# A change to a kernel

A Trainium2 kernel in raw Bass. Each change is traced through the code before it is run; then its result is given, and at the end why.

## The inputs

From the reference program:

~~~python
kernel_name = 'mk_adj_ffn_d4_adj_256_16a8cf'
~~~

The reference program's inputs, by name, type and shape:

~~~text
x: float32 [2708, 256]
adj: float32 [2708, 2708]
L0_gnn_W: float32 [256, 512]
L0_ffn_router_w: float32 [32, 256]
L0_ffn_router_b: float32 [32]
L0_ffn_W1: float32 [32, 256, 64]
L0_ffn_b1: float32 [32, 64]
L0_ffn_W2: float32 [32, 64, 256]
L0_ffn_b2: float32 [32, 256]
L1_gnn_W1: float32 [256, 256]
L1_gnn_b1: float32 [256]
L1_gnn_W2: float32 [256, 256]
L1_gnn_b2: float32 [256]
L1_gnn_W3: float32 [256, 256]
L1_gnn_b3: float32 [256]
L1_gnn_g1: float32 [256]
L1_gnn_be1: float32 [256]
L1_gnn_g2: float32 [256]
L1_gnn_be2: float32 [256]
L1_gnn_g3: float32 [256]
L1_gnn_be3: float32 [256]
L1_ffn_gate_w: float32 [256, 8]
L1_ffn_gate_b: float32 [8]
L1_ffn_W1: float32 [8, 256, 512]
L1_ffn_b1: float32 [8, 512]
L1_ffn_W2: float32 [8, 512, 256]
L1_ffn_b2: float32 [8, 256]
L2_gnn_W_proj: float32 [256, 256]
L2_gnn_b_proj: float32 [256]
L2_gnn_W_gcn: float32 [256, 256]
L2_gnn_b_gcn: float32 [256]
L2_ffn_Wg: float32 [256, 8]
L2_ffn_bg: float32 [8]
L2_ffn_bias: float32 [8]
L2_ffn_W1: float32 [8, 256, 512]
L2_ffn_b1: float32 [8, 512]
L2_ffn_W2: float32 [8, 512, 256]
L2_ffn_b2: float32 [8, 256]
L3_gnn_Wm: float32 [256, 256]
L3_gnn_al: float32 [64]
L3_gnn_ar: float32 [64]
L3_ffn_sW1: float32 [256, 256]
L3_ffn_sb1: float32 [256]
L3_ffn_sW2: float32 [256, 128]
L3_ffn_sb2: float32 [128]
L3_ffn_sW3: float32 [128, 256]
L3_ffn_sb3: float32 [256]
L3_ffn_eW1: float32 [4, 256, 128]
L3_ffn_eb1: float32 [4, 128]
L3_ffn_eW2: float32 [4, 128, 64]
L3_ffn_eb2: float32 [4, 64]
L3_ffn_eW3: float32 [4, 64, 256]
L3_ffn_eb3: float32 [4, 256]
L3_ffn_gW: float32 [256, 4]
L3_ffn_gb: float32 [4]
~~~

## The kernel

This version passes the check below. Parts that the changes do not touch are left out, as marked.

~~~python
from contextlib import ExitStack
import numpy as np
import concourse.bass as bass
from concourse import mybir
F32 = mybir.dt.float32
F16 = mybir.dt.float16
ALU = mybir.AluOpType
ACT = mybir.ActivationFunctionType
AX = mybir.AxisListType
N = 2708
D = 256
P = 128
# ... lines 13 to 21 left out
PR = KT // 2
# ... lines 23 to 56 left out
HS = D + 2
def build(nc, io):
    ctx = ExitStack()
    with ctx:
# ... lines 61 to 71 left out
        nrow = X2[:, :].rearrange("p (t d) -> p t d", t=KT)
# ... lines 73 to 75 left out
        HAh = R2[:, 0:KT * HS // 2].bitcast(F16).rearrange("p (k d) -> p k d", d=HS)
# ... lines 77 to 136 left out
        dinv = sb("dinv", [P, KT])
# ... lines 138 to 148 left out
        ps = ctx.enter_context(nc.psum_tensor("ps", [P, 8, 512], F32))
# ... lines 150 to 172 left out
        hh = work(2560, 512, F16).rearrange("p (u t n) -> p u t n", u=2, t=4)
# ... lines 174 to 198 left out
            def wait(self, eng, n, count):
                if count > 0:
                    eng.wait_ge(self[n], self.base[n] + count)
# ... lines 202 to 237 left out
        def const_first(v):
            v.memset(eps[:, :], LN_EPS).then_inc(LC["v"], 1)
            v.memset(mhalf[:, :], -0.5).then_inc(LC["v"], 1)
            v.memset(HAh[:, :, D:D + 1], 1.0).then_inc(LC["v"], 1)
# ... lines 242 to 262 left out
        class Weights:
# ... lines 264 to 276 left out
            def act(self, act, first=0, last=None):
                for b in range(first, self.n if last is None else last):
                    m = self.base + b
                    act.wait_ge(WS[f"ld{m % 4}"], 16 * (m // 4) + 16)
                    act.activation(self.hi[:, self.at(b)], wstage[:, m % 4, 0:self.width], ACT.Copy).then_inc(WS["hi"], 1)
# ... lines 282 to 299 left out
        def root_act(act, q, n, s):
            k = ac.inc(act.activation(nrt[:, 5, q:q + n], mvt[:, q:q + n, 1], ACT.Ln, bias=eps[:, 0:1]))
            act.wait_ge(ac.sem, k)
            act.activation(nrt[:, 0, q:q + n], nrt[:, 5, q:q + n], ACT.Exp, scale=-0.5).then_inc(s["le"], 1)
# ... lines 304 to 311 left out
            k = dv.inc(v.scalar_tensor_tensor(nrt[:, 2, q:q + n], nrt[:, 1, q:q + n], -0.5, r, ALU.mult, ALU.mult))
            v.wait_ge(dv.sem, k)
            op = v.scalar_tensor_tensor(nrt[:, 3, q:q + n], nrt[:, 2, q:q + n], 1.5, r, ALU.add, ALU.mult)
            if not last:
                return op
            v.wait_ge(dv.sem, dv.inc(op))
            return v.scalar_tensor_tensor(nrt[:, 4, q:q + n], mvt[:, q:q + n, 0], -1.0, nrt[:, 3, q:q + n],
                                          ALU.mult, ALU.mult)
        def normal(act, out, src, q):
            return act.activation(out, src, ACT.Identity, bias=nrt[:, 4, q:q + 1], scale=nrt[:, 3, q:q + 1])
        def wait_all(v):
            v.wait_ge(dv.sem, dv.n)
        xtp = xt[:, :, :, :].rearrange("p (u h) q c -> p u h q c", u=2)
        def pair(i):
            return slice(2 * i, 2 * i + 2)
        def bank2(b):
            return ps[:, b, :].rearrange("p (a d) -> p a d", a=2)
        def low_half(v, s, j, b):
            s.wait(v, "xh", j + 1)
            v.tensor_tensor(xtp[:, j % 2, 1, :, :], ps[:, b, :].rearrange("p (q c) -> p q c", q=4), xtp[:, j % 2, 0, :, :],
                            ALU.subtract).then_inc(s["xl"], 1)
        def aggregates(v, s, i, k):
            v.wait_ge(dv.sem, k)
            aggregate(v, 2 * (i % 3))
            aggregate(v, 2 * (i % 3) + 1).then_inc(s["ag"], 1)
        def scales(v, s, j):
            s.wait(v, "le", j + 1)
            newton(v, 2 * (j % 3), 2).then_inc(s["rs"], 1)
        def normals(act, s, j):
            s.wait(act, "rs", j + 1)
            s.wait(act, "t", j - 1)
            for a in range(2):
                op = normal(act, yln[:, 2 * (j % 2) + a, :], x[:, 2 * j + a, :], 2 * (j % 3) + a)
            op.then_inc(s["y"], 1)
        def turns(pe, s, j, b):
            s.wait(pe, "y", j + 1)
            s.wait(pe, "xl", j - 1)
            for a in range(2):
                for f in range(FT):
                    mm = pe.transpose(ps[:, b, (2 * a + f) * P:(2 * a + f + 1) * P],
                                      yln[:, 2 * (j % 2) + a, f * P:(f + 1) * P], ident[:, :])
            mm.then_inc(s["t"], 1)
        def high_half(act, s, j, b):
            s.wait(act, "t", j + 1)
            s.wait(act, "mm", j - 1)
            act.activation(xtp[:, j % 2, 0, :, :], ps[:, b, :].rearrange("p (q c) -> p q c", q=4), ACT.Copy)\
               .then_inc(s["xh"], 1)
        class S0:
            def __init__(self):
                self.st = Stage("seq", tx=PR, xe=PR, ag=PR, le=PR, rs=PR, y=PR, t=PR, xh=PR, xl=PR, mm=PR, xa=PR,
                                hh=PR, hl=PR)
                self.done = [self.st.end("hl")]
            def pe(self, pe):
                s = self.st
                w = [z[:, 0:4 * D].rearrange("p (s f d) -> p f s d", s=2, f=FT) for z in (WH, WLo)]
                pe.wait_ge(LC["id"], 16)
                def turn_in(j):
                    for c, (a, b) in enumerate(XCH):
                        if j == a:
                            pe.wait_ge(LC[f"x{c}"], 16)
                    s.wait(pe, "xe", j - 1)
                    for a in range(2):
                        for f in range(FT):
                            q = 2 * a + f
                            mm = pe.transpose(ps[:, 2 + j % 2, q * P:(q + 1) * P],
                                              xT[:, f, (2 * j + a) * P:(2 * j + a + 1) * P], ident[:, :])
                    mm.then_inc(s["tx"], 1)
                def linear(j):
                    if j == 0:
                        after(pe, W[0])
                    s.wait(pe, "xl", j + 1)
                    s.wait(pe, "xa", j - 1)
                    s.wait(pe, "hl", j - 1)
                    for a in range(2):
                        out = ps[:, 4 + 2 * (j % 2) + a, :].rearrange("p (s d) -> p s d", s=2)
                        for f in range(FT):
                            mm = mm3(pe, out, xtp[:, j % 2, 0, 2 * a + f, :], xtp[:, j % 2, 1, 2 * a + f, :],
                                     w[0][:, f], w[1][:, f], start=f == 0, stop=f == FT - 1)
                    mm.then_inc(s["mm"], 1)
                turn_in(0)
# ... lines 392 to 409 stand in the diff
                        W[0].act(act)
# ... lines 411 to 423 stand in the diff
                s = self.st
                const_first(v)
                for i in range(PR + 5):
                    k = None
                    j = i - 5
                    if 0 <= j < PR:
                        b = 4 + 2 * (j % 2)
                        s.wait(v, "hh", j + 1)
                        v.tensor_tensor(x[:, pair(j), :], x[:, pair(j), :], ps[:, b:b + 2, 0:D], ALU.add).then_inc(s["xa"], 1)
                        v.tensor_tensor(HAl[:, pair(j), :], ps[:, b:b + 2, D:2 * D], HAh[:, pair(j), 0:D], ALU.subtract)\
                         .then_inc(s["hl"], 1)
                    if i < PR:
                        s.wait(v, "xe", i + 1)
                        for a in range(2):
                            k = stats(v, x[:, 2 * i + a, :], 2 * (i % 3) + a)
                    if 0 <= i - 3 < PR:
                        low_half(v, s, i - 3, (i - 3) % 2)
                    if i < PR:
                        aggregates(v, s, i, k)
                    if 0 <= i - 1 < PR:
                        scales(v, s, i - 1)
        class C0:
            def __init__(self, experts, route):
                n = 16 * (KT // 4)
                self.st = Stage("seq", g0=n + 16, g1=n + 16, g2=n, g3=n, ta=PR, ag=PR, le=PR, rs=PR, y=PR, t=PR, xh=PR, xl=PR,
                                mm=PR, nn=PR, hh=PR, hl=PR)
                self.experts, self.route = experts, route
                self.done = [self.st.end("hl")]
            def pool(self, pool):
                s = self.st
                after(pool, self.route, self.experts, W[1])
                for t in range(KT):
                    if t >= 4:
                        s.wait(pool, "ta", (t - 4) // 2 + 1)
                    pool.indirect_dma_start(yg1[:, t % 4, :], None, ys_dram[0:TILES[E0] * P, :],
                                            bass.IndirectOffsetOnAxis(ap=posu[:, 0, t:t + 1], axis=0)).then_inc(s[f"g{t % 4}"], 16)
            def pe(self, pe):
                s = self.st
                after(pe, self.experts, W[1])
                a0, n0 = _ROWS["L1_b1"]
# ... lines 464 to 469 stand in the diff
                            mm3(pe, out, xtp[:, j % 2, 0, 2 * a + f, :], xtp[:, j % 2, 1, 2 * a + f, :],
                                WH[:, f * D:(f + 1) * D], WLo[:, f * D:(f + 1) * D], start=f == 0)
                        pe.matmul(out, ones16[:, 0:P], rowh[:, a0:a0 + n0], start=False, stop=False)
# ... lines 473 to 501 stand in the diff
                    for t in (2 * i, 2 * i + 1):
                        v.wait_ge(s[f"g{t % 4}"], s.at(f"g{t % 4}") + 16 * (t // 4) + 16)
                    t, u = 2 * i, 2 * i % 4
                    if i < PR - 1:
                        op = v.scalar_tensor_tensor(x[:, pair(i), :], yg1[:, u:u + 2, :], 0.0, x[:, pair(i), :], ALU.max, ALU.add)
                    else:
                        v.scalar_tensor_tensor(x[:, t, :], yg1[:, u, :], 0.0, x[:, t, :], ALU.max, ALU.add)
                        op = v.scalar_tensor_tensor(x[0:LAST, t + 1, :], yg1[0:LAST, u + 1, :], 0.0, x[0:LAST, t + 1, :],
                                                    ALU.max, ALU.add)
                    op.then_inc(s["ta"], 1)
                for i in range(PR + 5):
                    j = i - 5
                    if 0 <= j < PR:
                        s.wait(v, "hh", j + 1)
                        for a in range(2):
                            t = 2 * j + a
                            op = v.scalar_tensor_tensor(HAl[:, t, :], ps[:, 4 + j % 2, a * D:(a + 1) * D], dinv[:, t:t + 1],
                                                        HAh[:, t, 0:D], ALU.mult, ALU.subtract)
                        op.then_inc(s["hl"], 1)
                    if i < PR:
                        take(i)
                    if 0 <= i - 3 < PR:
                        low_half(v, s, i - 3, 2 + (i - 3) % 2)
                    if i < PR:
                        s.wait(v, "ta", i + 1)
                        for a in range(2):
                            k = stats(v, x[:, 2 * i + a, :], 2 * (i % 3) + a)
                    if i < PR:
                        aggregates(v, s, i, k)
                    if 0 <= i - 1 < PR:
                        scales(v, s, i - 1)
        def expert_rows(sp, s):
            src = ys_dram[0:2 * NP, :].rearrange("(a t p) n -> p a t n", a=2, p=P)
            for t in range(KT):
                if t >= 4:
                    s.wait(sp, "ta", (t - 4) // 2 + 1)
                sp.dma_start(yg2[:, t % 4, :, :], src[:, :, t, :]).then_inc(s[f"d{t % 4}"], 16)
        def take_two(v, s, i):
            for t in (2 * i, 2 * i + 1):
                v.wait_ge(s[f"d{t % 4}"], s.at(f"d{t % 4}") + 16 * (t // 4) + 16)
                m = LAST if t == KT - 1 else P
                k = dv.inc(v.scalar_tensor_tensor(x[0:m, t, :], yg2[0:m, t % 4, 0, :], sm[0:m, 0, t, :], x[0:m, t, :],
                                                  ALU.mult, ALU.add))
            v.wait_ge(dv.sem, k)
            for t in (2 * i, 2 * i + 1):
                m = LAST if t == KT - 1 else P
                op = v.scalar_tensor_tensor(x[0:m, t, :], yg2[0:m, t % 4, 1, :], sm[0:m, 1, t, :], x[0:m, t, :],
                                            ALU.mult, ALU.add)
            op.then_inc(s["ta"], 1)
        class C1:
            GR = -(-PR // 2)
            xg4 = XX[:, 0:2048].bitcast(F16).rearrange("p (u h f t c) -> p u h f t c", u=2, h=2, f=FT, t=4)
            th = XX[:, 2048:3072].rearrange("p (m n) -> p m n", m=FT)
            h2 = XX[:, 3072:5120].bitcast(F16).rearrange("p (u h m t c) -> p u h m t c", u=2, h=2, m=FT, t=4)
            def __init__(self, experts, before):
                n = 16 * (KT // 4)
                self.st = Stage("seq", d0=n + 16, d1=n + 16, d2=n, d3=n, ta=PR, ag=PR, le=PR, rs=PR, y=PR, t=PR, xh=PR, xl=PR,
                                fm=self.GR, th=self.GR, h2h=self.GR, h2l=self.GR, mm=PR, hh=PR, hl=PR)
                self.experts, self.before = experts, before
                self.done = [self.st.end("hl")]
            def tiles(self, g):
                return 4 if 4 * g + 4 <= KT else KT - 4 * g
            def sp(self, sp):
                after(sp, self.experts, W[2], *self.before)
                expert_rows(sp, self.st)
            def pool(self, pool):
                s = self.st
                after(pool, *self.before)
                for i in range(PR):
                    s.wait(pool, "ag", i + 1)
                    root_pool(pool, 2 * (i % 3), 2, s)
            def pe(self, pe):
                s = self.st
                after(pe, self.experts, W[2], *self.before)
                def project(g):
                    n = self.tiles(g)
                    s.wait(pe, "xl", min(2 * g + 2, PR))
                    s.wait(pe, "th", g)
                    for m in range(FT):
                        out = ps[:, 4 + m, 0:n * P].rearrange("p (t c) -> p t c", c=P)
                        for f in range(FT):
                            w = f * D + m * P
                            mm = mm3(pe, out, WH[:, w:w + P], WLo[:, w:w + P], self.xg4[:, g % 2, 0, f, 0:n, :],
                                     self.xg4[:, g % 2, 1, f, 0:n, :], start=f == 0, stop=f == FT - 1)
                    mm.then_inc(s["fm"], 1)
                def linear(j):
                    g = j // 2
                    s.wait(pe, "h2l", g + 1)
                    s.wait(pe, "hl", j - 1)
                    for a in range(2):
                        t = 2 * (j % 2) + a
                        for f in range(FT):
                            w = 2 * D + f * D
                            mm = mm3(pe, ps[:, 6 + j % 2, a * D:(a + 1) * D], self.h2[:, g % 2, 0, f, t, :],
                                     self.h2[:, g % 2, 1, f, t, :], WH[:, w:w + D], WLo[:, w:w + D],
# ... lines 597 to 616 stand in the diff
                        s.wait(act, "t", j + 1)
                        s.wait(act, "fm", g - 1)
                        out = self.xg4[:, g % 2, 0, :, 2 * (j % 2):2 * (j % 2) + 2, :].rearrange("p f a c -> p a f c")
                        act.activation(out, ps[:, 2 + j % 2, :].rearrange("p (a f c) -> p a f c", a=2, f=FT), ACT.Copy)\
                           .then_inc(s["xh"], 1)
                    j = i - 4
                    if 0 <= j < PR and (j % 2 == 1 or j == PR - 1):
                        g = j // 2
                        n = self.tiles(g)
                        s.wait(act, "fm", g + 1)
                        s.wait(act, "h2l", g)
                        for m in range(FT):
                            op = act.activation(self.th[:, m, 0:n * P], ps[:, 4 + m, 0:n * P], ACT.Tanh,
                                                bias=cols[:, b0 + m:b0 + m + 1])
                        op.then_inc(s["th"], 1)
                        s.wait(act, "th", g + 1)
# ... lines 633 to 642 stand in the diff
                for i in range(PR + 10):
                    j = i - 9
                    if 0 <= j < PR:
                        s.wait(v, "hh", j + 1)
                        v.tensor_tensor(HAl[:, pair(j), :], bank2(6 + j % 2), HAh[:, pair(j), 0:D], ALU.subtract)\
                         .then_inc(s["hl"], 1)
                    if i < PR:
                        take_two(v, s, i)
                    j = i - 3
                    if 0 <= j < PR:
                        g = j // 2
                        s.wait(v, "xh", j + 1)
                        ts = slice(2 * (j % 2), 2 * (j % 2) + 2)
                        hi, lo = (self.xg4[:, g % 2, h, :, ts, :].rearrange("p f a c -> p a f c") for h in range(2))
                        v.tensor_tensor(lo, ps[:, 2 + j % 2, :].rearrange("p (a f c) -> p a f c", a=2, f=FT), hi, ALU.subtract)\
                         .then_inc(s["xl"], 1)
                    if i < PR:
                        s.wait(v, "ta", i + 1)
                        for a in range(2):
                            k = stats(v, x[:, 2 * i + a, :], 2 * (i % 3) + a)
                    if i < PR:
                        aggregates(v, s, i, k)
                    if 0 <= i - 1 < PR:
                        scales(v, s, i - 1)
                    j = i - 5
                    if 0 <= j < PR and (j % 2 == 1 or j == PR - 1):
                        g = j // 2
                        n = self.tiles(g)
                        s.wait(v, "h2h", g + 1)
                        v.tensor_tensor(self.h2[:, g % 2, 1, :, 0:n, :], self.th[:, :, 0:n * P].rearrange("p m (t c) -> p m t c", c=P),
                                        self.h2[:, g % 2, 0, :, 0:n, :], ALU.subtract).then_inc(s["h2l"], 1)
        class C2:
            def __init__(self, experts):
                n = 16 * (KT // 4)
                self.st = Stage("seq", d0=n + 16, d1=n + 16, d2=n, d3=n, ta=PR, ag=PR, le=PR, rs=PR, y=PR, t=PR, xh=PR, xl=PR,
                                tx=PR, xe=PR, pz=2)
                self.experts = experts
                self.done = [self.st.end("xl"), self.st.end("xe"), self.st.end("pz")]
            def sp(self, sp):
                after(sp, self.experts, W[3])
                expert_rows(sp, self.st)
            def pe(self, pe):
                s = self.st
                after(pe, self.experts)
                for i in range(PR + 2):
                    j = i - 1
                    if 0 <= j < PR:
                        s.wait(pe, "ta", j + 1)
                        s.wait(pe, "xe", j - 1)
                        for a in range(2):
                            for f in range(FT):
                                q = 2 * a + f
                                mm = pe.transpose(ps[:, j % 2, q * P:(q + 1) * P], x[:, 2 * j + a, f * P:(f + 1) * P],
                                                  ident[:, :])
                        mm.then_inc(s["tx"], 1)
                        turns(pe, s, j, 2 + j % 2)
            def columns(self, dst, j):
                return dst[:, :, 2 * j * P:2 * (j + 1) * P].rearrange("p f (a c) -> p a f c", a=2)
            def tile(self, b):
                return ps[:, b, :].rearrange("p (a f c) -> p a f c", a=2, f=FT)
            def act(self, act):
                s = self.st
                after(act, self.experts)
                for i in range(PR + 3):
                    if i < PR:
                        s.wait(act, "ag", i + 1)
                        root_act(act, 2 * (i % 3), 2, s)
                    if 0 <= i - 1 < PR:
                        normals(act, s, i - 1)
                    j = i - 2
                    if 0 <= j < PR:
                        s.wait(act, "tx", j + 1)
                        act.activation(self.columns(xT, j), self.tile(j % 2), ACT.Copy).then_inc(s["xe"], 1)
                        s.wait(act, "t", j + 1)
                        act.activation(self.columns(XH, j), self.tile(2 + j % 2), ACT.Copy).then_inc(s["xh"], 1)
            def dve(self, v):
                s = self.st
                after(v, self.experts)
                for i in range(PR + 3):
                    if i < PR:
# ... lines 723 to 742 left out
        class Rows:
# ... lines 744 to 767 left out
            def high(self, act, s, t, turned):
                s.wait(act, "rs", t + 1)
                act.activation(yln[:, t % 4, :], x[:, t, :], ACT.Identity, bias=nrt[:, 4, t % 4:t % 4 + 1],
                               scale=nrt[:, 3, t % 4:t % 4 + 1]).then_inc(s["y"], 1)
# ... lines 772 to 775 left out
                act.activation(row[:, t % 3, 0:D], yln[:, t % 4, :], ACT.Copy).then_inc(s["rh"], 1)
# ... lines 777 to 779 left out
            def away(self, act, s, t, turned):
                s.wait(act, "t", turned + t + 1)
                s.wait(act, "lg", t - 3)
                act.activation(xt[:, t % 4, :, :].rearrange("p q c -> p (q c)"), ps[:, 2 + t % 2, 0:D].bitcast(F16), ACT.Copy)\
                   .then_inc(s["xv"], 1)
                act.dma_start(xrows[t * P:(t + 1) * P, :], row[:, t % 3, :]).then_inc(s[f"sr{t % 3}"], 16)
        def statistics(v, s, t, q):
            k = stats(v, x[:, t, :], q)
            v.wait_ge(dv.sem, k)
            aggregate(v, q).then_inc(s["ag"], 1)
# ... lines 790 to 793 left out
        class P0:
            def __init__(self, flow):
                self.rows = Rows(E0, 4 * D, ["router_b"])
                self.st = Stage("seq", **{f"d{4 + u}": 16 * len(range(u, KT, 3)) for u in range(3)},
                                **{f"w{u}": 16 * len(range(u, KT, 4)) for u in range(4)},
                                hi=KT, lo=KT, used=KT, ev=KT, ag=KT, le=KT, t=KT, zp=1, **Rows.totals())
# ... lines 800 to 817 left out
            def pe(self, pe):
                s, rows = self.st, self.rows
                for t in range(KT):
# ... lines 821 to 824 left out
                    for k in range(KT):
# ... lines 826 to 831 left out
                        mm = three(pe, out, pr, k, HAh, HAl, D + 1, k == 0, k == KT - 1)
# ... lines 833 to 836 left out
            def act(self, act):
                s, rows = self.st, self.rows
                def split(t):
# ... lines 840 to 845 left out
                    act.activation(pslot(t % 4)[:, 0], aslot(4 + t % 3), ACT.Copy).then_inc(s["hi"], 1)
                for t in range(3):
                    split(t)
                for t in range(KT + 2):
                    if 0 <= t - 2 < KT:
                        rows.away(act, s, t - 2, 0)
                    if 0 <= t - 1 < KT:
                        s.wait(act, "ag", t)
                        root_act(act, (t - 1) % 4, 1, s)
# ... lines 855 to 887 left out
        class P1:
            def __init__(self, flow, free, kept):
                self.rows = Rows(E1, 6 * D, ["gate_b"])
                T3 = 3 * KT
                self.st = Stage("seq", **{f"d{u}": 16 * T3 // 6 for u in range(6)}, d6=16 * KT, cb=KT,
                                used=T3, e1=T3, ev=T3, ag=T3 + KT, le=T3 + KT, ny=2 * KT, xh=2 * KT, xl=2 * KT, mm=2 * KT,
                                hh=2 * KT, hl=2 * KT, t=T3, dg=14, gm=4, gb=4, **Rows.totals())
                self.flow, self.free, self.kept = flow, free, kept
                self.H = [(HAh, HAl), (HBh, HBl), (HAh, HAl)]
# ... lines 897 to 909 left out
            def pe(self, pe):
# ... lines 911 to 921 left out
                def turn(m):
                    s.wait(pe, "ny", m + 1)
                    s.wait(pe, "xl", m - 1)
                    for f in range(FT):
                        mm = pe.transpose(ps[:, 2 + m % 2, f * P:(f + 1) * P], nrow[:, m % KT, f * P:(f + 1) * P], ident[:, :])
                    mm.then_inc(s["t"], 1)
                def linear(m):
                    s.wait(pe, "xl", m + 1)
                    s.wait(pe, "hl", m - 1)
                    out = ps[:, 4 + m % 2, 0:D]
                    for f in range(FT):
                        w = 2 * D * (m // KT + 1) + f * D
                        mm3(pe, out, xt[:, m % 4, f, :], xt[:, m % 4, 2 + f, :], WH[:, w:w + D], WLo[:, w:w + D], start=f == 0)
                    a, n = _ROWS[f"L1_b{m // KT + 2}"]
                    pe.matmul(out, ones16[:, 0:P], rowh[:, a:a + n], start=False, stop=False)
                    pe.matmul(out, ones16[:, 0:P], rowl[:, a:a + n], start=False, stop=True).then_inc(s["mm"], 1)
                for n in range(T3):
# ... lines 939 to 943 left out
                    for k in range(KT):
# ... lines 945 to 951 left out
                        if 0 <= m < 2 * KT and k == 19:
                            linear(m)
# ... lines 954 to 965 left out
            def act(self, act):
                s, rows = self.st, self.rows
                def raw(m):
                    s.wait(act, "used", m + 1)
                    s.wait(act, "ev", m - 1)
                    act.activation(etmp[:, m % 2, :], ps[:, m % 2, 0:D], ACT.Relu, scale=dinv[:, m % KT:m % KT + 1])\
                       .then_inc(s["e1"], 1)
                def right(m):
                    t, h = m % KT, self.H[m // KT + 1][0]
                    s.wait(act, "mm", m + 1)
                    act.activation(h[:, t, 0:D], ps[:, 4 + m % 2, 0:D], ACT.Identity, scale=dinv[:, t:t + 1]).then_inc(s["hh"], 1)
                def turned(m):
                    s.wait(act, "t", m + 1)
                    s.wait(act, "mm", m - 3)
                    act.activation(xt[:, m % 4, 0:2, :], ps[:, 2 + m % 2, 0:D].rearrange("p (f c) -> p f c", f=FT), ACT.Copy)\
                       .then_inc(s["xh"], 1)
                for i in range(3):
                    s.wait(act, "gm", i + 1)
                    act.activation(gbe[:, i, :, :].rearrange("p w n -> p (w n)"), ps[:, 5 + i, :], ACT.Copy).then_inc(s["gb"], 1)
                s.wait(act, "gm", 4)
                act.activation(bgh[:, :], ps[0:1, 4, 0:D], ACT.Copy).then_inc(s["gb"], 1)
                for n in range(1, 3 * KT + 2):
# ... lines 988 to 990 left out
                    if m < 2 * KT:
                        if m % KT:
                            right(m - 1)
                        s.wait(act, "ag", m + 1)
                        root_act(act, m % 4, 1, s)
# ... lines 996 to 1002 left out
                    if t < KT:
                        for i in range(2):
                            s.wait(act, "ag", 2 * KT + 2 * t + i + 1)
                            root_act(act, t % 4 + (4 if i == 0 else 0), 1, s)
                        rows.high(act, s, t, 2 * KT)
            def dve(self, v):
# ... lines 1009 to 1018 left out
                def add(m):
                    t = m % KT
                    s.wait(v, "e1", m + 1)
                    v.tensor_tensor(nrow[:, t, :], nrow[:, t, :], etmp[:, m % 2, :], ALU.add).then_inc(s["ev"], 1)
                    s.wait(v, "ev", m + 1)
                def right(m):
                    t, (h, l) = m % KT, self.H[m // KT + 1]
                    s.wait(v, "hh", m + 1)
                    v.scalar_tensor_tensor(l[:, t, :], ps[:, 4 + m % 2, 0:D], dinv[:, t:t + 1], h[:, t, 0:D], ALU.mult, ALU.subtract)\
                     .then_inc(s["hl"], 1)
                def norm(m, q):
                    t, i = m % KT, m // KT
                    k = dv.inc(v.scalar_tensor_tensor(yln[:, t % 4, :], nrow[:, t, :], mvt[:, q, 0:1], gbe[:, i, 0, :],
                                                      ALU.subtract, ALU.mult))
                    v.wait_ge(dv.sem, k)
                    return v.scalar_tensor_tensor(nrow[:, t, :], yln[:, t % 4, :], nrt[:, 3, q:q + 1], gbe[:, i, 1, :],
# ... lines 1035 to 1039 left out
                for m in range(3 * KT):
# ... lines 1041 to 1043 left out
                    k = stats(v, nrow[:, t, :], q)
                    v.wait_ge(dv.sem, k)
                    aggregate(v, q).then_inc(s["ag"], 1)
# ... lines 1047 to 1062 left out
                    v.wait_ge(dv.sem, dv.inc(v.tensor_tensor(x[:, t, :], x[:, t, :], nrow[:, t, :], ALU.add)))
# ... lines 1064 to 1069 left out
        class P2:
            def __init__(self, flow, free, top):
                self.rows = Rows(E1, 4 * D, ["bg", "bias"])
                self.st = Stage("seq", **{f"d{4 + u}": 16 * len(range(u, KT, 3)) for u in range(3)}, r=KT, th=KT, zp=1,
                                hi=KT, lo=KT, used=KT, ev=KT, ag=KT, le=KT, t=KT, **Rows.totals())
# ... lines 1075 to 1090 left out
            def pe(self, pe):
                s, rows = self.st, self.rows
                for t in range(KT):
# ... lines 1094 to 1097 left out
                    for k in range(KT):
# ... lines 1099 to 1104 left out
                        three(pe, out, pr, k, HAh, HAl, D, k == 0, False)
# ... lines 1106 to 1110 left out
            def pool(self, pool):
                s = self.st
                for t in range(KT + 1):
                    if t >= 1:
                        s.wait(pool, "ag", t)
# ... lines 1116 to 1118 left out
            def act(self, act):
                s, rows = self.st, self.rows
                def split(t):
# ... lines 1122 to 1126 left out
                    act.activation(pslot(t % 4)[:, 0], a, ACT.Copy).then_inc(s["hi"], 1)
# ... lines 1128 to 1349 left out
        class Degrees:
# ... lines 1351 to 1353 left out
            def pool(self, pool):
                self.st.wait(pool, "d", 1)
                pool.tensor_tensor(dinv[:, :], degs[:, :], mhalf[:, 0:1].to_broadcast([P, KT]), ALU.pow).then_inc(self.st["r"], 1)
            def dve(self, v):
# ... lines 1358 to 1361 left out
                v.wait_ge(dv.sem, dv.inc(v.tensor_tensor(dtmp[:, 0, :], degs[:, :], dinv[:, :], ALU.mult)))
                k = dv.inc(v.scalar_tensor_tensor(dtmp[:, 1, :], dtmp[:, 0, :], -0.5, dinv[:, :], ALU.mult, ALU.mult))
                v.wait_ge(dv.sem, k)
                v.scalar_tensor_tensor(dinv[:, :], dtmp[:, 1, :], 1.5, dinv[:, :], ALU.add, ALU.mult).then_inc(s["ok"], 1)
# ... lines 1366 to 1383 left out
        class Experts:
# ... lines 1385 to 1431 left out
            def pe(self, pe):
# ... lines 1433 to 1463 left out
                def result(j):
# ... lines 1465 to 1467 left out
                    for t in range(HT):
                        w = W2[:, :, dyn(at[j] * 2 + t * D, D)]
                        pe.matmul(ps[:, 4 + u, :].rearrange("p (h d) -> p h d", h=2), hh[:, u, t, :], w, start=t == 0, stop=False)
# ... lines 1471 to 1485 left out
            def act(self, act):
                after(act, self.route)
                s, E, HT, J, e = self.st, self.E, self.HT, self.J, {}
                def turned(j):
# ... lines 1490 to 1492 left out
                    act.activation(xf[:, u, :, :].rearrange("p i n -> p (i n)"), ps[:, u, 0:D].bitcast(F16), ACT.Copy)\
                       .then_inc(s["xf"], 1)
                def hidden(j):
# ... lines 1496 to 1500 left out
                    for t in range(HT):
                        sc = cols[:, dyn(e[j] + _COLS["L0_half"], 1)] if E == E0 else 1.0
                        op = act.activation(hact[:, u, t, :], ps[:, 2 + u, t * P:(t + 1) * P], self.func,
                                            bias=cols[:, dyn(e[j] * HT + (self.b1 + t), 1)], scale=sc)
# ... lines 1505 to 1507 left out
                    act.activation(hh[:, u, 0:HT, :], hact[:, u, 0:HT, :], ACT.Copy).then_inc(s["hi"], 1)
# ... lines 1509 to 1518 left out
            def dve(self, v):
                s, HT, J = self.st, self.HT, self.J
                def low(j):
                    u = j % 2
                    s.wait(v, "hi", j + 1)
                    v.tensor_tensor(hl[:, u, 0:HT, :], hact[:, u, 0:HT, :], hh[:, u, 0:HT, :], ALU.subtract).then_inc(s["lo"], 1)
# ... lines 1525 to 1625 left out
        class Gates:
# ... lines 1627 to 1652 left out
            def act(self, act):
# ... lines 1654 to 1659 left out
                for g in range(self.groups):
                    n = min(4 * P, NP - 4 * P * g)
                    s.wait(act, "tr", g + 1)
                    act.activation(cwh[0:self.E, 4 * P * g:4 * P * g + n], ps[0:self.E, 2 + g % 2, 0:n], ACT.Copy)\
# ... lines 1664 to 1713 left out
        class LN:
# ... lines 1715 to 1746 left out
            def dve(self, v):
# ... lines 1748 to 1757 left out
                def scale(c, u):
# ... lines 1759 to 1773 left out
                def step(k, u):
                    low(k - 2, u)
                    centre(k, u)
                    scale(k - 1, 1 - u)
                centre(0, 0)
                centre(1, 1)
                scale(0, 0)
                self.loop(v, step)
                low(CH - 2, 0)
                scale(CH - 1, 1)
                low(CH - 1, 1)
            def act(self, act):
# ... lines 1786 to 1791 left out
                def root(c, u):
# ... lines 1793 to 1796 left out
                    act.activation(ln_sd[:, u, :], ln_sd[:, u, :], ACT.Exp, scale=-0.5).then_inc(s["sd"], 1)
                    act.wait_ge(s["sd"], s.at("sd") + 2 * c + 2)
                    act.activation(ln_r2[:, u, :], ln_sd[:, u, :], ACT.Square).then_inc(s["rs"], 1)
                def high(c, u):
                    act.wait_ge(s["y"], s.at("y") + c + 1)
                    y = ln_d[:, u, :, :]
                    if self.gamma is not None:
                        g0, b0 = self.gamma
                        y = self.src[:, :, chunk(c)]
                        for f in range(FT):
                            op = act.activation(self.src[:, f, chunk(c)], ln_d[:, u, f, :], ACT.Identity,
                                                scale=cols[:, g0 + f:g0 + f + 1], bias=cols[:, b0 + f:b0 + f + 1])
                        op.then_inc(s["g"], 1)
                        act.wait_ge(s["g"], s.at("g") + c + 1)
                    act.activation(XH[:, :, chunk(c)], y, ACT.Copy).then_inc(s["hi"], 1)
# ... lines 1812 to 1822 left out
        class GAT:
# ... lines 1824 to 1929 left out
            def act(self, act):
                after(act, *self.before)
                s = self.st
                def body(t, u):
                    act.wait_ge(s["mm"], t + 1)
                    act.activation(self.ht[:, dyn(t, 1), :], ps[:, 4 + u:5 + u, 0:D], ACT.Copy).then_inc(s["fr"], 1)
                self.tiles(act, body)
                act.wait_ge(s["e"], 1)
                act.activation(gv[:, 2, :], gv[:, 1, :], ACT.Exp, scale=0.8).then_inc(s["ex"], 1)
                act.activation(gv[:, 3, :], gv[:, 1, :], ACT.Exp, scale=0.2).then_inc(s["ex"], 1)
                act.activation(gv[:, 4, :], gv[:, 0, :], ACT.Exp).then_inc(s["ex"], 1)
                for g in range(6):
                    n = min(4 * P, NP - 4 * P * g)
                    act.wait_ge(s["tr"], g + 1)
                    act.activation(self.QT[0:HEADS, 4 * P * g:4 * P * g + n], ps[0:HEADS, g % 2, 0:n], ACT.Copy)\
# ... lines 1945 to 1947 left out
                def body(n, k, u, turn):
                    if not (isinstance(n, int) and n < 2):
                        act.wait_ge(s["used"], n - 1)
                    for h in range(HEADS):
                        act.activation(self.G[:, u:u + 1, h * HF:(h + 1) * HF], self.ht[:, dyn(k, 1), h * HF:(h + 1) * HF],
                                       ACT.Copy, scale=zp[:, dyn(HEADS * k + h, 1)])
                    act.activation(self.G[:, u, 4 * HF:].rearrange("p (h c) -> p h c", h=HEADS),
                                   zp[:, dyn(HEADS * k, HEADS)].rearrange("p (h o) -> p h o", o=1).to_broadcast([P, HEADS, 32]),
                                   ACT.Copy).then_inc(s["gg"], 1)
                def release(x):
# ... lines 1958 to 1960 left out
                    for p in range(2):
                        act.activation(self.NUM[:, p, :].rearrange("p (c n) -> p c n", c=2), ps[:, 2 * p:2 * p + 2, 0:CW],
                                       ACT.Copy).then_inc(s["ev"], 1)
                def invert(x):
# ... lines 1965 to 1967 left out
                    act.activation(self.INV, self.INV, ACT.Exp, scale=-1.0).then_inc(s["inv"], 1)
                def spread(x):
                    act.wait_ge(s["nt"], 2 * x + 2)
                    for h in range(HEADS):
                        src, dst = self.halves(h)
                        for d in dst:
                            act.activation(self.IB[d, h // 2, :], self.INV[src], ACT.Copy).then_inc(s["sp"], 1)
# ... lines 1975 to 2054 left out
        class FFN3:
# ... lines 2056 to 2113 left out
            def act(self, act):
                after(act, *self.before)
                s = self.st
                with act.Fori(0, CH) as c:
                    for i in range(9):
# ... lines 2119 to 2127 left out
                        act.activation(self.hi[:, i, :], src, ACT.Copy).then_inc(s["hi"], 1)
# ... lines 2129 to 2358 left out
~~~

## The check

Each version is built for the chip and then run in the instruction-level simulator with its race detector on. The run must end, and the outputs must be finite and agree with the reference within bounds. A version can fail by a data race, a semaphore race, a deadlock, NaN or inf, wrong values, a read of memory that it has not written, or a refusal by the build. The simulator fills memory that was never written with NaN and refuses most reads of bytes that still belong to an earlier tile. The race detector takes semaphore waits and drains, with what follows from them, as order. Queue order serves between TensorE's matmuls and transposes, except in the row-tile case below; on another engine it does not order a compute instruction's write after an earlier compute instruction's read, whatever the distance. It also counts as data races, when nothing orders them, two engines on one PSUM bank and 32-partition quadrant, reads included; two matmuls from different row tiles of one tiling mode into one bank and quadrant; and two Pool instructions in which different Q7 cores both read or both write the same 16 partitions, the cores being counted from each operand's start partition. A wait on an engine's compute instruction covers its earlier compute instructions. Most reads of SBUF or PSUM bytes last written under another tensor's name are refused, padding included.

## Change 1, to the kernel above

~~~diff
--- before.py
+++ after.py
@@ -392,18 +392,29 @@
                 for i in range(PR + 3):
                     if i + 1 < PR:
                         turn_in(i + 1)
+                    if 0 <= i - 3 < PR:
+                        linear(i - 3)
                     if 0 <= i - 1 < PR:
                         turns(pe, s, i - 1, (i - 1) % 2)
-                    if 0 <= i - 3 < PR:
-                        linear(i - 3)
             def act(self, act):
                 s = self.st
                 act.preload_act_table_set("natural_log_exp_and_others")
                 act.wait_ge(LC["v"], 3)
+                def rows_in(i):
+                    s.wait(act, "tx", i + 1)
+                    act.activation(x[:, pair(i), :], bank2(2 + i % 2), ACT.Copy).then_inc(s["xe"], 1)
+                rows_in(0)
                 for i in range(PR + 4):
+                    if i + 1 < PR:
+                        rows_in(i + 1)
+                    j = i - 4
+                    if 0 <= j < PR:
+                        s.wait(act, "mm", j + 1)
+                        b = 4 + 2 * (j % 2)
+                        act.activation(HAh[:, pair(j), 0:D], ps[:, b:b + 2, D:2 * D], ACT.Copy).then_inc(s["hh"], 1)
+                    if 0 <= i - 2 < PR:
+                        high_half(act, s, i - 2, (i - 2) % 2)
                     if i < PR:
-                        s.wait(act, "tx", i + 1)
-                        act.activation(x[:, pair(i), :], bank2(2 + i % 2), ACT.Copy).then_inc(s["xe"], 1)
                         s.wait(act, "ag", i + 1)
                         root_act(act, 2 * (i % 3), 2, s)
                     if i == 1:
@@ -411,13 +422,6 @@
                     if 0 <= i - 1 < PR:
                         act.wait_ge(s["xe"], s.at("xe") + i)
                         normals(act, s, i - 1)
-                    if 0 <= i - 2 < PR:
-                        high_half(act, s, i - 2, (i - 2) % 2)
-                    j = i - 4
-                    if 0 <= j < PR:
-                        s.wait(act, "mm", j + 1)
-                        b = 4 + 2 * (j % 2)
-                        act.activation(HAh[:, pair(j), 0:D], ps[:, b:b + 2, D:2 * D], ACT.Copy).then_inc(s["hh"], 1)
             def pool(self, pool):
                 W[0].pool(pool)
             def dve(self, v):
@@ -464,6 +468,7 @@
                 def linear(j):
                     s.wait(pe, "xl", j + 1)
                     s.wait(pe, "hl", j - 1)
+                    s.wait(pe, "nn", j - 1)
                     for a in range(2):
                         out = ps[:, 4 + j % 2, a * D:(a + 1) * D]
                         for f in range(FT):
@@ -473,29 +478,29 @@
                         mm = pe.matmul(out, ones16[:, 0:P], rowl[:, a0:a0 + n0], start=False, stop=True)
                     mm.then_inc(s["mm"], 1)
                 for i in range(PR + 3):
+                    if 0 <= i - 3 < PR:
+                        linear(i - 3)
                     if 0 <= i - 1 < PR:
                         turns(pe, s, i - 1, 2 + (i - 1) % 2)
-                    if 0 <= i - 3 < PR:
-                        linear(i - 3)
             def act(self, act):
                 s = self.st
                 for i in range(PR + 4):
+                    j = i - 4
+                    if 0 <= j < PR:
+                        s.wait(act, "mm", j + 1)
+                        for a in range(2):
+                            t = 2 * j + a
+                            op = act.activation(HAh[:, t, 0:D], ps[:, 4 + j % 2, a * D:(a + 1) * D], ACT.Identity,
+                                                scale=dinv[:, t:t + 1])
+                        op.then_inc(s["hh"], 1)
+                        act.activation(nrow[:, pair(j), :], bank2(4 + j % 2), ACT.Copy).then_inc(s["nn"], 1)
+                    if 0 <= i - 2 < PR:
+                        high_half(act, s, i - 2, 2 + (i - 2) % 2)
                     if i < PR:
                         s.wait(act, "ag", i + 1)
                         root_act(act, 2 * (i % 3), 2, s)
                     if 0 <= i - 1 < PR:
                         normals(act, s, i - 1)
-                    if 0 <= i - 2 < PR:
-                        high_half(act, s, i - 2, 2 + (i - 2) % 2)
-                    j = i - 4
-                    if 0 <= j < PR:
-                        s.wait(act, "mm", j + 1)
-                        act.activation(nrow[:, pair(j), :], bank2(4 + j % 2), ACT.Copy).then_inc(s["nn"], 1)
-                        for a in range(2):
-                            t = 2 * j + a
-                            op = act.activation(HAh[:, t, 0:D], ps[:, 4 + j % 2, a * D:(a + 1) * D], ACT.Identity,
-                                                scale=dinv[:, t:t + 1])
-                        op.then_inc(s["hh"], 1)
             def dve(self, v):
                 s = self.st
                 def take(i):
@@ -597,20 +602,22 @@
                                      start=f == 0, stop=f == FT - 1)
                     mm.then_inc(s["mm"], 1)
                 for i in range(PR + 8):
-                    if 0 <= i - 1 < PR:
-                        turns(pe, s, i - 1, 2 + (i - 1) % 2)
                     j = i - 3
                     if 0 <= j < PR and (j % 2 == 1 or j == PR - 1):
                         project(j // 2)
                     if 0 <= i - 7 < PR:
                         linear(i - 7)
+                    if 0 <= i - 1 < PR:
+                        turns(pe, s, i - 1, 2 + (i - 1) % 2)
             def act(self, act):
                 s = self.st
                 after(act, *self.before)
                 b0 = _COLS["b_proj"]
                 for i in range(PR + 9):
-                    if 0 <= i - 1 < PR:
-                        normals(act, s, i - 1)
+                    j = i - 8
+                    if 0 <= j < PR:
+                        s.wait(act, "mm", j + 1)
+                        act.activation(HAh[:, pair(j), 0:D], bank2(6 + j % 2), ACT.Copy).then_inc(s["hh"], 1)
                     j = i - 2
                     if 0 <= j < PR:
                         g = j // 2
@@ -633,10 +640,8 @@
                         s.wait(act, "mm", 2 * g - 2)
                         act.activation(self.h2[:, g % 2, 0, :, 0:n, :], self.th[:, :, 0:n * P].rearrange("p m (t c) -> p m t c", c=P),
                                        ACT.Copy).then_inc(s["h2h"], 1)
-                    j = i - 8
-                    if 0 <= j < PR:
-                        s.wait(act, "mm", j + 1)
-                        act.activation(HAh[:, pair(j), 0:D], bank2(6 + j % 2), ACT.Copy).then_inc(s["hh"], 1)
+                    if 0 <= i - 1 < PR:
+                        normals(act, s, i - 1)
             def dve(self, v):
                 s = self.st
                 after(v, *self.before)
~~~

### Trace

1. The hunks, in order.
   - S0.pe: `linear(i - 3)` moves above `turns(i - 1)`; banks 4-7 and 0-1.
   - S0.act: new `rows_in`, run one pair ahead (banks 2-3, `x`, `xe`). The `hh` copy and `high_half` move above `root_act`.
   - C0.pe: `linear` gains `s.wait(pe, "nn", j - 1)` and moves above `turns`; banks 4-5.
   - C0.act: the `hh` block and `high_half` move to the top. Within the block the `HAh` activations now precede the `nrow` copy (`nn`).
   - C1.pe: `turns` goes last. C1.act: `hh` goes first, `normals` last.

2. S0 deadlock: can running ahead close a cycle?
   - PR is 11, since 2708 rows make 22 tiles. At entry PE issues `turn_in(0)` and ACT `rows_in(0)`.
   - Trip 0: PE `turn_in(1)` waits for xe count 0 and is free. ACT `rows_in(1)` waits for tx 2, which PE supplies.
   - Trip 5: PE `turn_in(6)` wants xe 5, from ACT trip 3. `linear(2)` wants xl 3, from DVE trip 5, whose `low_half(2)` wants xh 3 from ACT trip 4. `turns(4)` wants y 5 from ACT trip 5.
   - ACT trip 5 wants tx 7 (PE trip 5 start), mm 2 (PE trip 4), t 4 (PE trip 4) and ag 6 (DVE trip 5).
   - Trip 13: `linear(10)` wants xl 11, from DVE trip 13. Every edge points backwards or to something already issued in the same trip, so no cycle forms.

3. S0 memory: is `rows_in(i + 1)` safe against bank reuse?
   - `turn_in(j)` waits for xe j-1, so `rows_in(j-2)` has left bank 2+j%2. `act.wait_ge(s["xe"], s.at("xe") + i)` still covers the rows `normals(i-1)` reads.
   - DVE's xa write of pair j waits for hh j+1. On ACT that sits in trip j+4, after `normals(j)` in trip j+1.
   - Banks 4-7: DVE reads them only after hh, and hh is the sole ACT read there. These orders hold.

4. C0 deadlock: does the added `nn` wait stall?
   - `linear(j)` wants nn j-1, i.e. the copy of pair j-2, done in ACT trip j+2; PE is in trip j+3. That copy needs mm j-1, from PE trip j+1.
   - For j = 2: nn 1, from ACT trip 4 after mm 1 from PE trip 3. No stall follows.
   - This wait orders PE's rewrite of bank 4+j%2 after ACT's `nrow` read.

5. C0 bank sharing: who else touches bank 4+j%2 while `nn` reads it?
   - ACT now issues, for pair j, two `HAh` activations from `ps[:, 4 + j % 2, ...]`, then `op.then_inc(s["hh"], 1)`, then `act.activation(nrow[:, pair(j), :], bank2(4 + j % 2), ACT.Copy).then_inc(s["nn"], 1)`.
   - DVE issues `s.wait(v, "hh", j + 1)` and then `scalar_tensor_tensor(HAl[:, t, :], ps[:, 4 + j % 2, a * D:(a + 1) * D], ...)`.
   - For j = 0: hh reaches 1 when `HAh[:, 1, 0:D]` is written. DVE may then read bank 4 on all 128 partitions, and ACT's next instruction reads bank 4 on all 128.
   - Could another wait order them? DVE never waits on nn. ACT's `nn` copy waits on nothing after mm 1, and within C0 hl is waited on only by PE in `linear(j)`.
   - In the old order the `nrow` copy came before the hh increment, so the hh wait covered it. That cover is gone, for j = 0 through 10.
   - The Trainium skill's PSUM page says ScalarE and VectorE reads of one bank and quadrant together raise `PSUM_COLLISION`, reads against reads included, and that colliding readers mostly get wrong data. The check counts such a pair as a data race.

6. C0, other banks: `high_half(j)` reads bank 2+j%2 and `low_half(j)` waits for its xh. `turns(j)` waits for xl j-1. Ordered.

7. C1: is `nrt` still safe when the root runs on Pool and `normals` goes last?
   - DVE `scales(j+3)` in trip j+4 rewrites the slot `normals(j)` reads. The same DVE trip first waits for xh j+2, made in ACT trip j+3, after `normals(j)` in trip j+1.
   - Progress at trip 9: PE `linear(2)` wants h2l 2, from DVE trip 8; ACT hh(1) wants mm 2, from PE trip 8. `project(4)` for j = 9 comes in PE trip 12 and wants xl 10, from DVE trip 12. `normals(8)` wants rs 9, from DVE trip 9.
   - Banks 6-7 have one ACT reader, before hh. No fault found here.

8. Weighing: S0 and C1 hold, and no deadlock was found. The C0 swap leaves ACT's `nrow` read and DVE's `HAl` read of one bank with nothing ordering them, in every pair. PE was given a new wait but DVE was not. The values would stay finite and probably right in simulation, so the forecast is the race detector reporting a PSUM bank conflict.

Verdict before the run: it fails with a data race (chance of passing: 4 in 100).

### Result

The version failed with a data race.

~~~text
PsumBankConflict: PSUM bank conflict (core 0): DVE READ(ps) and the earlier Activation READ(ps) both use PSUM bank 4, partitions 0-31, and nothing orders them: the earlier instruction is Activation instruction #430 and engine DVE is only synchronized with Activation instructions through #429.
Prior Instruction I-3088 : ACT Activation out=[dt.float32@X2_set:[[5632, 128], [1, 512]]] in=[dt.float32@ps_set+2048:[[4096, 128], [1, 512]], 0, 1, 0] func=ActivationFunctionType.Copy  update:S[seq_nn]++1
Current Instruction I-11548 : DVE TensorScalarPtr wait:S[seq_hh]>=12 out=[dt.float16@R2_set+5676:[[11308, 128], [1, 256]]] in=[dt.float32@ps_set+2048:[[4096, 128], [1, 256]], dt.float32@dinv_set:[[22, 128], [1, 1]], dt.float16@R2_set:[[11308, 128], [1, 256]]] op0=AluOpType.mult reverse0=False op1=AluOpType.subtract reverse1=False apply_transpose=False is_tensor_scalar_addr=False is_scalar_tensor_tensor=True is_tensor_tensor_scan=False negate_second_output=False 
~~~

## Trying a fix

Step 5 found this fault. Activation #430 is the `nn` copy reading bank 4; #429 is the second `HAh` activation. DVE's `seq_hh>=12` likely means j = 0 after S0's 11 increments. DVE must also wait for `nn`; this keeps the new ACT order.

~~~diff
--- before.py
+++ after.py
@@ -519,4 +519,5 @@
                     if 0 <= j < PR:
                         s.wait(v, "hh", j + 1)
+                        s.wait(v, "nn", j + 1)
                         for a in range(2):
                             t = 2 * j + a
~~~

DVE's read of bank 4+j%2 now follows ACT's `nrow` copy for all eleven pairs, and the stage's last `hl` again covers `nn`. The copy needs only mm j+1, which ACT already awaits before `hh`, so no cycle is added. The count j+1 reaches PR, the stage's total. The remaining risk is a later fault in C0 or C1 that the first report hid; the traced orders there hold. Chance of passing: 92 in 100.

The patched version passed the check.

The run confirms that waiting for `nn` ends the conflict and that no further fault shows in the simulator; the patched version was not run on a chip. It cures the fault by ruling out any overlap of DVE's `HAl` read with the `nrow` copy of the same pair. "DVE must also wait" is too strong: issuing that copy before the `HAh` activations would also do. PE's `nn` wait is now redundant, since its `hl` wait implies it.

## Why change 1 failed

The deciding rule stands in the check's text: two engines on one PSUM bank and quadrant are a data race unless ordered, reads included. A wait on an engine's compute instruction covers its earlier compute instructions, not its later ones. Before the change, that cover protected these lines.

A run on a chip could go wrong too, where the two reads overlap in time: the collision that step 5 cites can return wrong data.

The trace in hindsight. The forecast was right, and step 5 decided it. The result itself reaches only pair 0 of C0. Because the patched version keeps the reordering of S0, C0 and C1 and passed, it settles the deadlock doubts of steps 2, 4 and 7 and the reuse doubts of steps 3 and 7 for the simulator. Step 8's remark that values would be "probably right in simulation" was a guess: the failing version's values were not shown.

To carry over. When instructions are reordered around a semaphore increment, list every access the increment used to cover, reads included. On PSUM, check that another engine waiting on it cannot enter a bank and quadrant that a now later instruction still reads or writes.
